# A change to a kernel

A Trainium2 kernel in Tile. Each change is traced through the code before it is run; then its result is given, and at the end why.

## The inputs

From the reference program:

~~~python
kernel_name = 'mk_sandwich_d4_jaxref_r8_61e971'
~~~

The reference program's inputs, by name, type and shape:

~~~text
L0_attn_x: float32 [8, 512, 128]
L0_attn_Wq: float32 [128, 128]
L0_attn_Wk: float32 [128, 128]
L0_attn_Wv: float32 [128, 128]
L0_ffn_W_r: float32 [128, 128]
L0_ffn_W_k: float32 [128, 128]
L0_ffn_W_v: float32 [128, 128]
L0_ffn_mu_r: float32 [128]
L0_ffn_mu_k: float32 [128]
L1_attn_t_k: float32 [128, 128]
L1_attn_t_v: float32 [128, 128]
L1_attn_t_q: float32 [128, 128]
L1_attn_W1: float32 [32, 128]
L1_attn_b1: float32 [32]
L1_attn_W2: float32 [128, 32]
L1_attn_b2: float32 [128]
L1_ffn_w_switch: float32 [128, 8]
L1_ffn_b_switch: float32 [8]
L1_ffn_w1: float32 [8, 128, 512]
L1_ffn_b1: float32 [8, 512]
L1_ffn_w2: float32 [8, 512, 128]
L1_ffn_b2: float32 [8, 128]
L2_attn_W_qkv: float32 [384, 128]
L2_ffn_gate_w: float32 [8, 128]
L2_ffn_ln_w: float32 [128]
L2_ffn_ln_b: float32 [128]
L2_ffn_fc1s: float32 [8, 512, 128]
L2_ffn_b1s: float32 [8, 512]
L2_ffn_fc2s: float32 [8, 128, 512]
L2_ffn_b2s: float32 [8, 128]
L3_attn_Wqkv: float32 [384, 128]
L3_attn_bqkv: float32 [384]
L3_attn_Wout: float32 [128, 128]
L3_attn_bout: float32 [128]
L3_ffn_W1: float32 [4, 128, 512]
L3_ffn_b1: float32 [4, 512]
L3_ffn_W2: float32 [4, 512, 128]
L3_ffn_b2: float32 [4, 128]
L3_ffn_Wu: float32 [128, 1]
L3_ffn_bu: float32 [1]
~~~

## The kernel

This version passes the check below. Parts that the changes do not touch are left out, as marked.

~~~python
from contextlib import ExitStack, contextmanager
import concourse.bass as bass
import concourse.tile as tile
from concourse import mybir
from concourse._compat import with_exitstack
F32 = mybir.dt.float32
I32 = mybir.dt.int32
AF = mybir.ActivationFunctionType
ALU = mybir.AluOpType
AX = mybir.AxisListType
PSUM = bass.MemoryType.PSUM
DRAM = bass.MemoryType.DRAM
P = 128
B = 8
S = 512
D = 128
NJ = S // P
NT = B * NJ
T = B * S
NE = 8
# ... lines 21 to 49 left out
class Ctx:
    def __init__(self, es: ExitStack, tc: tile.TileContext, consts: bass.AP):
# ... lines 52 to 56 left out
        self.dram = pool("dram", 1, space=DRAM)
        self.c = self.keep.tile([P, C_ALL], F32, name="consts_sb", tag="consts_sb")
        nc.sync.dma_start(self.c, consts)
        self.ident = self.c[:, C_ID : C_ID + P]
        self.triu = self.c[:, C_TRIU : C_TRIU + P]
        self.ones = self.keep.tile([P, P], F32, name="ones", tag="ones")
        nc.vector.memset(self.ones, 1.0)
        self.mhalf = self.keep.tile([P, 8], F32, name="mhalf", tag="mhalf")
        nc.vector.memset(self.mhalf, -0.5)
        self.x = [self.keep.tile([P, NJ, D], F32, name=f"x{b}", tag=f"x{b}") for b in range(B)]
# ... lines 67 to 74 stand in the diff
    def layer(self, name, ring=0):
        self.side = bass.opposite_side(self.side)
        self.ring = ring
        self.turn = 0
        with ExitStack() as es:
            self.w = es.enter_context(self.tc.tile_pool(name=name, bufs=2, side=self.side))
            self.ps = es.enter_context(self.tc.tile_pool(name=name + "_ps", bufs=2, space=PSUM))
            if ring:
                es.enter_context(self.tc.manual_schedule())
            yield
    def bank(self, name):
        self.turn += 1
        return self.ps.tile([P, 512], F32, name=name, tag=f"bank{self.turn % self.ring}", bufs=1)
    def tr(self, name):
        return self.bank(name) if self.ring else self.ps.tile([P, 512], F32, name=name, tag="tr")
    def big(self, name):
        return self.ps.tile([P, 2, 512], F32, name=name, tag="s")
    def acc(self, name):
        return self.bank(name) if self.ring else self.ps.tile([P, 512], F32, name=name, tag="o")
    def work(self, shape, name, bufs=2, dtype=F32):
        return self.w.tile(shape, dtype, name=name, tag=name, bufs=bufs)
    def common(self, shape, name, bufs=2, dtype=F32):
        return self.shared.tile(shape, dtype, name=name, tag=name, bufs=bufs)
    def const(self, shape, name, dtype=F32):
        return self.home.tile(shape, dtype, name=name, tag=name)
    def transposed(self, w, name, out=None):
        nc = self.nc
# ... lines 102 to 108 stand in the diff
        for at in range(0, k, 4):
            m = min(4, k - at)
            t = self.tr("wtr")
            for i in range(m):
                nc.tensor.transpose(t[:cols, i * n : (i + 1) * n], raw[:, at + i, :], self.ident[:n, :n])
            nc.vector.tensor_copy(out[:, at * n : (at + m) * n], t[:cols, : m * n])
        return out
    def row(self, v, name):
        t = self.const([P, v.shape[0]], name)
        self.nc.sync.dma_start(t, v.partition_broadcast(P))
        return t
# ... lines 120 to 126 stand in the diff
        for i in range(f // P):
            nc.tensor.transpose(t[:, i * n : (i + 1) * n], raw[:, i * P : (i + 1) * P], self.ident[:n, :n])
        nc.vector.tensor_copy(out.rearrange("p f e -> p (f e)"), t[:, : f // P * n])
        return out
    def stats(self, src):
        nc = self.nc
        st = self.common([P, NJ, 6], "ln_st", bufs=6)
        mv = self.common([P, NJ, 2], "ln_mv", bufs=6)
# ... lines 135 to 140 left out
        rs = self.common([P, NJ], "ln_rs", bufs=6)
        nc.gpsimd.tensor_tensor(rs, ve, self.mhalf[:, :NJ], ALU.pow)
        return mv, rs
    def norm(self, dst, src):
        mv, rs = self.stats(src)
        for j in range(NJ):
            self.nc.vector.tensor_scalar(
# ... lines 148 to 167 stand in the diff
        t = self.tr("flip")
        for j in range(NJ):
            self.nc.tensor.transpose(t[:, j * P : (j + 1) * P], src[:, j, :], self.ident)
# ... lines 171 to 181 stand in the diff
        self.bulk = []
    def add(self, gen):
        self.first.append(gen)
    def add_bulk(self, gen):
        self.bulk.append(gen)
    def step(self, queue, gen):
        try:
            self.credit -= next(gen) or 0.0
        except StopIteration:
            queue.remove(gen)
# ... lines 192 to 197 stand in the diff
    def shorten(self, n):
        while len(self.bulk) > n:
            self.step(self.bulk, self.bulk[0])
    def drain(self, gen=None):
        if gen is not None:
            while gen in self.first:
                self.step(self.first, gen)
# ... lines 205 to 207 left out
class Attention:
    NPAD = 5
    LEAD = 6
    def __init__(self, cx: Ctx):
        self.cx = cx
        self.pads = []
        for i in range(self.NPAD):
            ts = [cx.const([P, NJ, 4, 32], f"pad_{w}{i}") for w in "qkv"]
            for w, t in zip("qkv", ts):
                cx.nc.gpsimd.memset(t, 0.0)
                if w != "q":
                    cx.nc.gpsimd.memset(t[:, :, :, 8:9], 1.0)
            self.pads.append(ts)
    def flipped(self, pad, name):
        cx, nc = self.cx, self.cx.nc
# ... lines 223 to 229 stand in the diff
        nc = self.cx.nc
        qp, kp, vp = self.pads[n % self.NPAD]
        nc.gpsimd.memset(qp[:, :, :, 8:9], 0.0)
        nc.gpsimd.tensor_copy(qp[:, :, :, 0:8], q)
        nc.gpsimd.tensor_copy(kp[:, :, :, 0:8], k)
        nc.gpsimd.tensor_copy(vp[:, :, :, 0:8], v)
    def run(self, n_calls, load, dst, done, scale, bg):
        cx, nc = self.cx, self.cx.nc
        total = NJ * n_calls
        qt, kt, qm, es, os, ots = {}, {}, {}, {}, {}, {}
        def score(g, h):
            n, c = divmod(g, NJ)
            qp = self.pads[n % self.NPAD][0]
            r = slice(32 * h, 32 * h + 32)
            s = cx.bank("at_s")
            nc.tensor.matmul(s, qt[n][r, c * P : (c + 1) * P], kt[n][r, :], start=True, stop=True)
            nc.vector.tensor_reduce(qp[:, c, h, 8:9], s, AX.X, ALU.max, negate=True)
        def weigh(g, h):
            n, c = divmod(g, NJ)
            r = slice(32 * h, 32 * h + 32)
# ... lines 250 to 256 stand in the diff
            if c == 0:
                os[n] = cx.ps.tile([P, S], F32, name="at_o", tag="o", bufs=1)
            vp = self.pads[n % self.NPAD][2]
            e = es.pop(g)
# ... lines 261 to 281 left out
        for g in range(-self.LEAD - 8, total + 2):
# ... lines 283 to 310 left out
            n, c = divmod(g - 1, NJ)
            if c == NJ - 1 and 0 <= n < n_calls:
                finish(n)
# ... lines 314 to 333 stand in the diff
            sb = cx.work([P, 3, D], "l0_qkv")
            nc.scalar.copy(sb.rearrange("p i d -> p (i d)"), ps[:, : 3 * D])
# ... lines 336 to 346 stand in the diff
        qkv = cx.work([P, 3, 4, 32], "l0_in", bufs=3)
        src = scratch[b, j].rearrange("i (h t) (u f) -> i (t u) h f", h=4, u=4)
        for i in range(3):
            nc.sync.dma_start(qkv[:, i], src[i])
        return [qkv[:, i].rearrange("p h (c d) -> p c h d", c=NJ) for i in range(3)]
    def dst(n):
        outs[n] = cx.work([P, 4, NJ, 8], "l0_out", bufs=3)
        return outs[n].rearrange("p h c d -> p c h d")
    def done(n):
        b, j = divmod(n, NJ)
        if j == 0:
            ys[b] = cx.work([P, NJ, D], "l0_y")
        dr = cx.dram.tile([P, D], F32, name=f"l0_o_{b}_{j}", tag=f"l0_o_{b}_{j}")
        nc.sync.dma_start(
            dr.rearrange("(h t) (u f) -> (t u) h f", h=4, u=4), outs.pop(n).rearrange("p h c d -> p h (c d)")
# ... lines 362 to 591 stand in the diff
    top = cx.work([P, n, 1], name + "_top")
    nc.vector.tensor_reduce(top, logits, AX.X, ALU.max)
    ex = cx.work([P, n, NE], name + "_ex")
    nc.vector.tensor_sub(ex, logits, top.to_broadcast([P, n, NE]))
    nc.scalar.activation(ex, ex, AF.Exp)
    inv = cx.work([P, n, 1], name + "_inv")
    nc.vector.tensor_reduce(inv, ex, AX.X, ALU.add)
    nc.vector.reciprocal(inv, inv)
    return top, ex, inv
def listed(cx: Ctx, name, sel, cap):
# ... lines 602 to 606 left out
    for half in range(2):
        ps = cx.acc(name + "_pre_ps")
# ... lines 609 to 619 left out
        first = cx.work([P, 1], name + "_first")
        nc.vector.tensor_copy(first, xs[:, 0:1])
        last = cx.work([P, 1], name + "_last")
# ... lines 623 to 629 left out
        for q in range(4):
            e = 4 * half + q
            r = slice(32 * q, 32 * q + 32)
            for s in range(ns):
                gs = cx.acc(name + "_row_ps")
# ... lines 635 to 644 left out
def as_indices(cx: Ctx, name, idx):
    t = cx.work(list(idx.shape), name, bufs=1, dtype=I32)
    cx.nc.vector.tensor_copy(t, idx)
    return t
def gather(nc, dst, table, idx):
    nc.gpsimd.indirect_dma_start(
        out=dst,
        out_offset=None,
# ... lines 653 to 687 stand in the diff
    nc.vector.tensor_mul(scale, scale, pmax)
    eq = cx.work([P, NT, NE], "l1f_eq")
    e8 = cx.c[:, C_E8 : C_E8 + NE].unsqueeze(1).to_broadcast([P, NT, NE])
    nc.vector.tensor_tensor(eq, logits, top.to_broadcast([P, NT, NE]), ALU.is_equal)
    nc.vector.tensor_mul(eq, eq, e8)
    best = cx.work([P, NT, 1], "l1f_best")
# ... lines 694 to 700 left out
    for e in range(NE):
# ... lines 702 to 710 left out
        xt = cx.work([D, cap], "l1f_xT")
        nc.vector.tensor_copy(xt, t[:, :cap])
        ht = cx.work([P, NF, cap], "l1f_hT")
# ... lines 714 to 741 left out
def l2_attn(cx: Ctx, W_qkv):
    nc = cx.nc
    H = 16
    A = D + H
# ... lines 746 to 750 left out
    for b in range(B):
        _, xt = cx.normed_flipped(b)
# ... lines 753 to 760 left out
        sq = cx.work([P, NJ, 2 * D], "l2a_sq")
# ... lines 762 to 771 left out
    for b in range(B):
        sp, vo = qks[b], vos[b]
        nc.scalar.activation(sp, sp, AF.Ln, bias=1.0)
        kv = cx.acc("l2a_kv_ps")
# ... lines 776 to 780 left out
        qt = cx.work([P, S], "l2a_qT")
        cx.flip(qt, sp[:, :, :D])
        op = cx.big("l2a_o_ps")
        for j in range(NJ):
            at = (j % 2) * A
# ... lines 786 to 789 left out
        for j in range(NJ):
            at = (j % 2) * A
# ... lines 792 to 799 left out
def l2_ffn(cx: Ctx, gate_w, ln_w, ln_b, fc1s, b1s, fc2s, b2s):
    nc = cx.nc
    F = 512
    NF = F // P
    cap = T // NE
    ns = cap // P
    R = D + NE
# ... lines 807 to 810 left out
    b2b = cx.row(b2s.rearrange("e d -> (e d)"), "w2f_b2")
    table = cx.dram.tile([T, R], F32, name="l2f_x", tag="l2f_x")
    summed = cx.dram.tile([T, D], F32, name="l2f_out", tag="l2f_out")
    by_tile = lambda t, b: t[b * S : (b + 1) * S, :].rearrange("(j p) d -> p j d", p=P)
    score = cx.work([P, NE, NT], "l2f_score", bufs=1)
    for b in range(B):
        xn, xt = cx.normed_flipped(b)
        nc.sync.dma_start(by_tile(summed, b), xn)
        ps = cx.acc("l2f_log_ps")
# ... lines 820 to 823 left out
        logits = cx.work([P, NJ, NE], "l2f_logits")
        nc.vector.tensor_copy(logits, ps[:, : NJ * NE].rearrange("p (j e) -> p j e", j=NJ))
        _, ex, inv = softmax_parts(cx, "l2f", logits)
# ... lines 827 to 840 left out
        ps = cx.acc("l2f_count_ps")
# ... lines 842 to 868 left out
    step = 1
# ... lines 870 to 884 left out
    for e in range(NE):
# ... lines 886 to 900 left out
        xt = cx.work([D, cap], "l2f_xT")
        nc.vector.tensor_copy(xt, t)
        ht = cx.work([P, NF, cap], "l2f_hT")
# ... lines 904 to 929 left out
def l3(cx: Ctx, at: Attention, ffn, Wqkv, bqkv, Wout, bout):
    nc = cx.nc
    H = 16
    G = H // 4
    w = cx.transposed(Wqkv, "w3a")
    wo = cx.transposed(Wout, "w3a_o")
    bb = cx.row(bqkv, "w3a_b")
    bo = cx.row(bout, "w3a_bo")
    rope = cx.c[:, C_ROPE : C_ROPE + NJ * 16].rearrange("p (j c d) -> p j c d", j=NJ, c=2)
# ... lines 939 to 947 stand in the diff
        v = vs[b] = cx.work([P, NJ, D], "l3_v")
# ... lines 949 to 955 stand in the diff
            cos = rope[:, j, 0, :].unsqueeze(1).to_broadcast([P, 2 * H, 8])
            lo = rope[:, j, 1, 0:4].unsqueeze(1).to_broadcast([P, 2 * H, 4])
            hi = rope[:, j, 1, 4:8].unsqueeze(1).to_broadcast([P, 2 * H, 4])
            nc.gpsimd.tensor_mul(qk[:, j], r, cos)
            u = cx.work([P, 2 * H, 8], "l3_u")
# ... lines 961 to 967 stand in the diff
            bg.drain(projects[b])
            if b + 1 < B:
                projects[b + 1] = project(b + 1)
                bg.add(projects[b + 1])
        v4 = vs[b].rearrange("p j (h d) -> p j h d", d=8)
        h = slice(4 * g, 4 * g + 4)
        k = slice(H + 4 * g, H + 4 * g + 4)
        return qks[b][:, :, h, :], qks[b][:, :, k, :], v4[:, :, h, :]
    def dst(n):
# ... lines 977 to 980 left out
    def done(n):
        b, g = divmod(n, G)
        if g == G - 1:
            bg.add(residual(b))
    def residual(b):
        yield
        ot = cx.work([P, S], "l3_oT", bufs=1)
        cx.flip(ot, os.pop(b))
        yield 0.5
        ps = cx.acc("l3_out_ps")
# ... lines 991 to 1002 stand in the diff
    projects[0] = project(0)
    bg.add(projects[0])
    ffn.load()
    at.run(B * G, load, dst, done, 8.0**-0.5, bg)
class L3Ffn:
    E, F = 4, 512
    NF = F // P
    def __init__(self, cx: Ctx, W1, b1, W2, b2, Wu, bu, out):
        self.cx = cx
        self.args = W1, b1, W2, b2, Wu, bu
        self.out = out
    def load(self):
        cx, nc = self.cx, self.cx.nc
        E, F, NF = self.E, self.F, self.NF
        W1, b1, W2, b2, Wu, bu = self.args
        self.wu = cx.const([D, 1], "w3f_u")
        nc.sync.dma_start(self.wu, Wu)
        self.nbu = cx.row(bu, "w3f_bu")
        self.b2 = cx.const([E, D], "w3f_b2")
        nc.sync.dma_start(self.b2, b2)
        self.raw_b1 = cx.const([E, F], "w3f_b1raw")
        nc.sync.dma_start(self.raw_b1, b1)
        self.b1c = None
        self.w1 = cx.const([D, E, F], "w3f_1")
        nc.sync.dma_start(self.w1, W1.rearrange("e d f -> d e f"))
        self.w2 = cx.const([P, E, NF, D], "w3f_2")
        for e in range(E):
            nc.sync.dma_start(self.w2[:, e], W2[e].rearrange("(f p) d -> p f d", p=P))
    def head(self, b, bg):
        cx, nc = self.cx, self.cx.nc
        E, F, NF = self.E, self.F, self.NF
# ... lines 1034 to 1046 left out
        xn = cx.work([P, NJ, D], "l3f_xn", bufs=1)
        yield from cx.norm_pieces(xn, cx.x[b])
        xt = cx.work([P, S], "l3f_xT")
        cx.flip(xt, xn)
        yield 0.5
        ps = cx.bank("l3f_u_ps")
# ... lines 1053 to 1072 left out
        ps = cx.bank("l3f_b2_ps")
        for j in range(NJ):
            js = slice(j * P, (j + 1) * P)
# ... lines 1076 to 1080 left out
    def body(self, b, bg, xt, wt, o):
        cx, nc = self.cx, self.cx.nc
        E, NF = self.E, self.NF
        hts = {}
        def hidden(e, f):
            if f == 0:
                hts[e] = cx.work([P, NF, S], "l3f_hT")
            hp = cx.bank("l3f_h_ps")
            nc.tensor.matmul(hp, self.w1[:, e, f * P : (f + 1) * P], xt, start=True, stop=True)
            nc.scalar.activation(hts[e][:, f], hp, AF.Relu, bias=self.b1c[:, f, e : e + 1])
        def result(e, j):
            js = slice(j * P, (j + 1) * P)
# ... lines 1093 to 1112 left out
        cx, nc = self.cx, self.cx.nc
# ... lines 1114 to 1118 left out
def kernel_body(ctx: ExitStack, tc: tile.TileContext, a: dict, out: bass.AP):
    cx = Ctx(ctx, tc, a["consts"])
    nc = tc.nc
    for b in range(B):
# ... lines 1123 to 1146 stand in the diff
    p = np.arange(P)
    c[:, C_ID : C_ID + P] = np.eye(P)
    c[:, C_TRIU : C_TRIU + P] = p[:, None] <= p[None, :]
    same = (p[:, None] // 8) == (p[None, :] // 8)
# ... lines 1151 to 1176 left out
def kernel(**inputs):
# ... lines 1178 to 1183 left out
    args = {
# ... lines 1185 to 1192 left out
~~~

## The check

Each version is built for the chip and then run in the instruction-level simulator with its race detector on. The run must end, and the outputs must be finite and agree with the reference within bounds. A version can fail by a data race, a semaphore race, a deadlock, NaN or inf, wrong values, a read of memory that it has not written, or a refusal by the build. The simulator fills memory that was never written with NaN and refuses most reads of bytes that still belong to an earlier tile. Tile gives a tile its slot at its first write; tiles of one tag take their slots in the order in which the code first writes them, while other ready work may be reordered; a deadlock over slots is found when the kernel is built. The race detector takes semaphore waits and drains, with what follows from them, as order. Queue order serves between TensorE's matmuls and transposes, except in the row-tile case below; on another engine it does not order a compute instruction's write after an earlier compute instruction's read, whatever the distance. It also counts as data races, when nothing orders them, two engines on one PSUM bank and 32-partition quadrant, reads included; two matmuls from different row tiles of one tiling mode into one bank and quadrant; and two Pool instructions in which different Q7 cores both read or both write the same 16 partitions, the cores being counted from each operand's start partition. A wait on an engine's compute instruction covers its earlier compute instructions. Most reads of SBUF or PSUM bytes last written under another tensor's name are refused, padding included.

## Change 1, to the kernel above

~~~diff
--- before.py
+++ after.py
@@ -67,8 +67,8 @@
         self.side = "left"
         self.home = self.keep
     @contextmanager
-    def between(self):
-        with self.tc.tile_pool(name="between", bufs=1) as self.home:
+    def phase(self, name):
+        with self.tc.tile_pool(name=name, bufs=1) as self.home:
             yield
         self.home = self.keep
     @contextmanager
@@ -102,7 +102,7 @@
         rows, cols = w.shape
         n = min(rows, P)
         k = rows // n
-        raw = self.common([P, 3 * P], "raw", bufs=3)[:n, : k * cols].rearrange("p (k c) -> p k c", k=k)
+        raw = self.work([P, 3 * P], "raw", bufs=3)[:n, : k * cols].rearrange("p (k c) -> p k c", k=k)
         nc.sync.dma_start(raw, w.rearrange("(k p) c -> p k c", p=n))
         if out is None:
             out = self.const([cols, rows], name)
@@ -120,7 +120,7 @@
     def columns(self, v, name):
         nc = self.nc
         n, f = v.shape
-        raw = self.common([NE, f], "raw_b")[:n]
+        raw = self.work([NE, f], "raw_b")[:n]
         nc.sync.dma_start(raw, v)
         out = self.const([P, f // P, n], name)
         t = self.tr("col")
@@ -148,20 +148,23 @@
                 dst[:, j, :], src[:, j, :], mv[:, j, 0:1], rs[:, j : j + 1], ALU.subtract, ALU.mult
             )
     def norm_pieces(self, dst, src):
+        nc = self.nc
         mv, rs = self.stats(src)
+        yield 1.6
         yield
-        yield
-        for j in range(NJ):
-            self.nc.vector.tensor_scalar(
-                dst[:, j, :], src[:, j, :], mv[:, j, 0:1], rs[:, j : j + 1], ALU.subtract, ALU.mult
+        off = self.common([P, NJ], "ln_off", bufs=6)
+        nc.vector.scalar_tensor_tensor(off, mv[:, :, 0], -1.0, rs, ALU.mult, ALU.mult)
+        for j in range(NJ):
+            nc.scalar.activation(
+                dst[:, j, :], src[:, j, :], AF.Identity, bias=off[:, j : j + 1], scale=rs[:, j : j + 1]
             )
-        yield
+        yield 0.5
     def add_norm(self, b, src):
-        t = self.common([P, NJ, D], "ln_out")
+        t = self.work([P, NJ, D], "ln_out")
         self.norm(t, src)
         self.nc.gpsimd.tensor_add(self.x[b], self.x[b], t)
     def normed(self, b, bufs=2):
-        xn = self.common([P, NJ, D], "xn", bufs=bufs)
+        xn = self.work([P, NJ, D], "xn", bufs=bufs)
         self.norm(xn, self.x[b])
         return xn
     def flip(self, dst, src):
@@ -171,11 +174,11 @@
         self.nc.scalar.copy(dst, t)
     def normed_flipped(self, b):
         xn = self.normed(b)
-        xt = self.common([P, S], "xnT")
+        xt = self.work([P, S], "xnT")
         self.flip(xt, xn)
         return xn, xt
 class Background:
-    def __init__(self, share=0.0):
+    def __init__(self, share):
         self.share = share
         self.credit = 0.0
         self.first = []
@@ -192,6 +195,10 @@
     def pull(self):
         self.credit = min(self.credit + self.share, 2 * self.share)
         for gen in list(self.first):
+            if self.credit <= 0.0:
+                break
+            self.first.remove(gen)
+            self.first.append(gen)
             self.step(self.first, gen)
         while self.bulk and self.credit > 0.0:
             self.step(self.bulk, self.bulk[0])
@@ -223,7 +230,7 @@
         t = cx.bank(name + "_ps")
         for c in range(NJ):
             nc.tensor.transpose(t[:, c * P : (c + 1) * P], pad[:, c].rearrange("p h d -> p (h d)"), cx.ident)
-        out = cx.work([P, S], name, bufs=4)
+        out = cx.work([P, S], name, bufs=4 if name == "at_k" else 2)
         nc.scalar.copy(out, t)
         return out
     def fill(self, n, q, k, v):
@@ -250,7 +257,7 @@
             s = cx.bank("at_st")
             nc.tensor.matmul(s, kt[n][r, c * P : (c + 1) * P], qm[n][r, :], start=True, stop=True)
             if g not in es:
-                es[g] = cx.work([P, 4, S], "at_e", bufs=3)
+                es[g] = cx.work([P, 4, S], "at_e", bufs=2)
             nc.scalar.activation(es[g][:, h, :], s, AF.Exp, scale=scale)
         def total_up(g):
             n, c = divmod(g, NJ)
@@ -314,20 +321,20 @@
             if is_s or is_t:
                 bg.pull()
         bg.drain()
-def l0_attn(cx: Ctx, at: Attention, Wq, Wk, Wv):
+def l0(cx: Ctx, at: Attention, Wq, Wk, Wv, mix, learn):
     nc = cx.nc
     wt = cx.const([D, 3, D], "w0")
     for i, w in enumerate((Wq, Wk, Wv)):
         cx.transposed(w, f"w0_{i}", wt[:, i, :])
     wt = wt.rearrange("p i d -> p (i d)")
-    xns, scratch, ys, outs, projects = {}, {}, {}, {}, {}
-    bg = Background()
+    xns, scratch, ys, outs, projects, finished = {}, {}, {}, {}, {}, []
+    bg = Background(1.6)
     def project(b):
         xn = xns[b] = cx.work([P, NJ, D], "l0_xn", bufs=4)
         yield from cx.norm_pieces(xn, cx.x[b])
-        xt = cx.common([P, S], "xnT")
+        xt = cx.work([P, S], "l0_xnT", bufs=1)
         cx.flip(xt, xn)
-        yield
+        yield 0.5
         for j in range(NJ):
             ps = cx.acc("l0_qkv_ps")
             nc.tensor.matmul(ps[:, : 3 * D], xt[:, j * P : (j + 1) * P], wt, start=True, stop=True)
@@ -336,11 +343,14 @@
             dr = cx.dram.tile([3, P, D], F32, name=f"l0_qkv_{b}_{j}", tag=f"l0_qkv_{b}_{j}")
             nc.sync.dma_start(dr.rearrange("i p d -> p i d"), sb)
             scratch[b, j] = dr
-            yield
+            yield 0.9
     def load(n):
         b, j = divmod(n, NJ)
         if j == 0:
             bg.drain(projects[b])
+            if b == 0:
+                bg.add(mix.load())
+                bg.add(learn.load())
             if b + 1 < B:
                 projects[b + 1] = project(b + 1)
                 bg.add(projects[b + 1])
@@ -362,230 +372,363 @@
         )
         nc.sync.dma_start(ys[b][:, j, :], dr)
         if j == NJ - 1:
-            bg.add(residual(b))
+            finished.append(b)
+    def residuals():
+        for b in range(B):
+            while b not in finished:
+                yield
+            for _ in range(6):
+                yield
+            yield from residual(b)
+            mix.ready.append(b)
     def residual(b):
         y, xn = ys.pop(b), xns.pop(b)
-        for _ in range(6):
-            yield
         nc.gpsimd.tensor_add(y, y, xn)
         yield
         st = cx.work([P, 6], "l0_st")
         nc.vector.bn_stats(st, y.rearrange("p j d -> p (j d)"))
         mv = cx.work([P, 2], "l0_mv")
         nc.vector.bn_aggr(mv, st)
-        yield
+        yield 0.8
         ps = cx.acc("l0_mean_ps")
         nc.tensor.matmul(ps[:, 0:1], cx.ones, mv[:, 0:1], start=True, stop=True)
-        yield
         mean = cx.work([P, 1], "l0_mean")
         nc.vector.tensor_scalar_mul(mean, ps[:, 0:1], 1.0 / P)
         dev = cx.work([P, 1], "l0_dev")
         nc.vector.tensor_sub(dev, mv[:, 0:1], mean)
         var = cx.work([P, 1], "l0_var")
         nc.vector.scalar_tensor_tensor(var, dev, dev, mv[:, 1:2], ALU.mult, ALU.add)
-        yield
+        yield 0.4
         ps = cx.acc("l0_var_ps")
         nc.tensor.matmul(ps[:, 0:1], cx.ones, var, start=True, stop=True)
-        yield
         ve = cx.work([P, 1], "l0_ve")
         nc.vector.tensor_scalar(ve, ps[:, 0:1], 1.0 / P, EPS, ALU.mult, ALU.add)
         rs = cx.work([P, 1], "l0_rs")
         nc.gpsimd.tensor_tensor(rs, ve, cx.mhalf[:, 0:1], ALU.pow)
-        yield
+        yield 0.2
         nc.vector.tensor_scalar(y, y, mean, rs, ALU.subtract, ALU.mult)
-        yield
-        t = cx.common([P, NJ, D], "ln_out")
+        yield 0.7
+        t = cx.work([P, NJ, D], "l0_ln", bufs=1)
         yield from cx.norm_pieces(t, y)
         nc.gpsimd.tensor_add(cx.x[b], cx.x[b], t)
+        yield
     projects[0] = project(0)
     bg.add(projects[0])
+    for chain in (residuals(), mix.chain(learn), learn.chain(), learn.serve_chain()):
+        bg.add(chain)
     at.run(B * NJ, load, dst, done, 1.0, bg)
-def l0_ffn(cx: Ctx, W_r, W_k, W_v, mu_r, mu_k):
-    nc = cx.nc
-    wr, wk, wv = (cx.transposed(w, f"w0f_{i}") for i, w in enumerate((W_r, W_k, W_v)))
-    mu = cx.const([D, 2], "mu")
-    nc.sync.dma_start(mu[:, 0:1], mu_r.rearrange("(d o) -> d o", o=1))
-    nc.sync.dma_start(mu[:, 1:2], mu_k.rearrange("(d o) -> d o", o=1))
-    nu = cx.const([D, 2], "nu")
-    nc.vector.tensor_scalar(nu, mu, -1.0, 1.0, ALU.mult, ALU.add)
-    for b in range(B):
-        xn = cx.normed(b)
-        xt = cx.work([P, S + 1], "l0f_xT")
-        nc.vector.memset(xt[:, 0:1], 0.0)
+class Mix:
+    def __init__(self, cx: Ctx, W_r, W_k, W_v, mu_r, mu_k):
+        self.cx = cx
+        self.args = W_r, W_k, W_v, mu_r, mu_k
+        self.ready = []
+    def chain(self, learn):
+        for b in range(B):
+            while b not in self.ready:
+                yield
+            yield from self.batch(b)
+            learn.ready.append(b)
+    def load(self):
+        cx, nc = self.cx, self.cx.nc
+        W_r, W_k, W_v, mu_r, mu_k = self.args
+        self.mu = cx.const([D, 2], "mu")
+        nc.sync.dma_start(self.mu[:, 0:1], mu_r.rearrange("(d o) -> d o", o=1))
+        nc.sync.dma_start(self.mu[:, 1:2], mu_k.rearrange("(d o) -> d o", o=1))
+        raws = []
+        for i, w in enumerate((W_r, W_k, W_v)):
+            raws.append(cx.work([P, D], f"l0f_raw{i}", bufs=1))
+            nc.sync.dma_start(raws[-1], w)
+        self.nu = cx.const([D, 2], "nu")
+        yield
+        yield
+        yield
+        nc.vector.tensor_scalar(self.nu, self.mu, -1.0, 1.0, ALU.mult, ALU.add)
+        t = cx.bank("l0f_w_ps")
+        for i in range(3):
+            nc.tensor.transpose(t[:, i * P : (i + 1) * P], raws[i], cx.ident)
+        w = cx.const([P, 3, P], "w0f")
+        nc.scalar.copy(w[:, 0:2, :].rearrange("p i d -> p (i d)"), t[:, : 2 * P])
+        nc.scalar.mul(w[:, 2, :], t[:, 2 * P : 3 * P], 0.5)
+        self.wr, self.wk, self.wv = (w[:, i, :] for i in range(3))
+        yield 0.4
+    def batch(self, b):
+        cx, nc = self.cx, self.cx.nc
+        mu, nu = self.mu, self.nu
+        xn = cx.work([P, NJ, D], "l0f_t")
+        yield from cx.norm_pieces(xn, cx.x[b])
+        xt = cx.work([P, S + 1], "l0f_xT", bufs=1)
+        nc.gpsimd.memset(xt[:, 0:1], 0.0)
         cx.flip(xt[:, 1:], xn)
+        yield 0.5
         mixed = []
         for i in range(2):
-            t = cx.work([P, S], f"l0f_prev{i}")
-            nc.vector.tensor_scalar_mul(t, xt[:, 0:S], nu[:, i : i + 1])
-            m = cx.work([P, S], f"l0f_mix{i}")
-            nc.vector.scalar_tensor_tensor(m, xt[:, 1:], mu[:, i : i + 1], t, ALU.mult, ALU.add)
+            m = cx.work([P, S], f"l0f_mix{i}", bufs=1)
+            nc.vector.tensor_scalar_mul(m, xt[:, 0:S], nu[:, i : i + 1])
+            nc.vector.scalar_tensor_tensor(m, xt[:, 1:], mu[:, i : i + 1], m, ALU.mult, ALU.add)
             mixed.append(m)
+            yield 1.0
         xr, xk = mixed
-        rp = cx.acc("l0f_r_ps")
+        kp = cx.bank("l0f_k_ps")
+        nc.tensor.matmul(kp, self.wk, xk, start=True, stop=True)
+        k = cx.work([P, S], "l0f_k", bufs=1)
+        nc.scalar.activation(k, kp, AF.Relu)
+        yield 0.9
+        nc.scalar.activation(k, k, AF.Square)
+        rp = cx.bank("l0f_r_ps")
         for j in range(NJ):
             js = slice(j * P, (j + 1) * P)
-            nc.tensor.matmul(rp[:, js], xr[:, js], wr, start=True, stop=True)
-        r = cx.work([P, S], "l0f_r")
-        nc.scalar.activation(r, rp, AF.Sigmoid)
-        kp = cx.acc("l0f_k_ps")
-        nc.tensor.matmul(kp, wk, xk, start=True, stop=True)
-        k = cx.work([P, S], "l0f_k")
-        nc.scalar.activation(k, kp, AF.Relu)
-        k2 = cx.work([P, S], "l0f_k2")
-        nc.vector.tensor_mul(k2, k, k)
-        vp = cx.acc("l0f_v_ps")
+            nc.tensor.matmul(rp[:, js], xr[:, js], self.wr, start=True, stop=True)
+        r = cx.work([P, S], "l0f_r", bufs=1)
+        nc.scalar.activation(r, rp, AF.Tanh, scale=0.5)
+        yield 0.9
+        vp = cx.bank("l0f_v_ps")
         for j in range(NJ):
             js = slice(j * P, (j + 1) * P)
-            nc.tensor.matmul(vp[:, js], k2[:, js], wv, start=True, stop=True)
-        o = cx.work([P, NJ, D], "l0f_o")
-        nc.vector.tensor_mul(o.rearrange("p j d -> p (j d)"), r, vp)
-        cx.add_norm(b, o)
-def l1_attn(cx: Ctx, t_k, t_v, t_q, W1, b1, W2, b2):
-    nc = cx.nc
+            nc.tensor.matmul(vp[:, js], k[:, js], self.wv, start=True, stop=True)
+        o = cx.work([P, NJ, D], "l0f_t")
+        nc.vector.scalar_tensor_tensor(o.rearrange("p j d -> p (j d)"), r, 1.0, vp, ALU.add, ALU.mult)
+        yield 0.9
+        t = cx.work([P, NJ, D], "l0f_t")
+        yield from cx.norm_pieces(t, o)
+        nc.gpsimd.tensor_add(cx.x[b], cx.x[b], t)
+        yield
+class Learn:
     H = 32
-    LR = 0.001
-    step = -LR * 2.0 / (S * D)
-    tk, tv, tq = (cx.transposed(w, f"w1a_{i}") for i, w in enumerate((t_k, t_v, t_q)))
-    ntv = cx.const([D, D], "w1a_ntv")
-    nc.vector.tensor_scalar_mul(ntv, tv, -1.0)
-    w1t = cx.transposed(W1, "w1a_w1t")
-    w2t = cx.transposed(W2, "w1a_w2t")
-    w2 = cx.const([D, H], "w1a_w2")
-    nc.sync.dma_start(w2, W2)
-    b1b = cx.row(b1, "w1a_b1")
-    b2b = cx.row(b2, "w1a_b2")
-    xts, after = [], []
-    for b in range(B):
-        xn = cx.normed(b)
-        xt = cx.work([P, S], f"l1a_xT{b}", bufs=1)
-        cx.flip(xt, xn)
-        xts.append(xt)
-    def erf_and_density(a):
-        w = lambda n: cx.work([P, NJ * H], "l1a_" + n)
-        c, x2, p, q = w("c"), w("x2"), w("p"), w("q")
+    RATE = -0.001 * 2.0 / (S * D)
+    def __init__(self, cx: Ctx, route, t_k, t_v, t_q, W1, b1, W2, b2):
+        self.cx = cx
+        self.route = route
+        self.args = t_k, t_v, t_q, W1, b1, W2, b2
+        self.ready = []
+        self.results = {}
+        self.loaded = False
+    def load(self):
+        cx, nc = self.cx, self.cx.nc
+        H = self.H
+        t_k, t_v, t_q, W1, b1, W2, b2 = self.args
+        raw = lambda name, shape: cx.work(shape, "l1a_raw_" + name, bufs=1)
+        k, v, q = (raw(n, [P, D]) for n in "kvq")
+        for t, w in ((k, t_k), (v, t_v), (q, t_q)):
+            nc.sync.dma_start(t, w)
+        w1 = raw("w1", [H, P])
+        nc.sync.dma_start(w1, W1)
+        self.w2 = cx.work([P, H], "l1a_w2")
+        nc.sync.dma_start(self.w2, W2)
+        self.bias = cx.work([P, D + H], "l1a_bias")
+        nc.sync.dma_start(self.bias[:, :D], b2.partition_broadcast(P))
+        nc.sync.dma_start(self.bias[:, D:], b1.partition_broadcast(P))
+        for _ in range(4):
+            yield
+        kv = raw("kv", [P, D])
+        nc.gpsimd.tensor_sub(kv, k, v)
+        w24 = raw("w24", [P, 4, H])
+        nc.gpsimd.tensor_copy(w24, self.w2.unsqueeze(1).to_broadcast([P, 4, H]))
+        yield
+        yield
+        t = cx.bank("l1a_w_ps")
+        nc.tensor.transpose(t[:, 0:P], kv, cx.ident)
+        nc.tensor.transpose(t[:, P : 2 * P], q, cx.ident)
+        nc.tensor.transpose(t[:, 2 * P : 3 * P], w24.rearrange("p i h -> p (i h)"), cx.ident)
+        nc.tensor.transpose(t[:, 3 * P : 3 * P + H], w1, cx.ident[:H, :H])
+        self.kvt = cx.const([P, D], "w1a_kvT")
+        self.qt = cx.const([P, D], "w1a_qT")
+        self.w2t = cx.work([P, D], "l1a_w2t")
+        w1t = raw("w1t", [P, H])
+        for i, (o, n) in enumerate(((self.kvt, D), (self.qt, D), (self.w2t, D), (w1t, H))):
+            nc.scalar.copy(o, t[:, i * P : i * P + n])
+        yield 0.6
+        t = cx.bank("l1a_kk_ps")
+        nc.tensor.matmul(t[:, 0:P], k, k, start=True, stop=True)
+        nc.tensor.matmul(t[:, P : 2 * P], k, q, start=True, stop=True)
+        nc.tensor.matmul(t[:, 2 * P : 2 * P + H], k, w1t, start=True, stop=True)
+        nc.tensor.matmul(t[:, 2 * P + H : 2 * P + 2 * H], q, w1t, start=True, stop=True)
+        self.kk = cx.const([P, 2, D], "w1a_kk")
+        nc.scalar.copy(self.kk.rearrange("p i d -> p (i d)"), t[:, : 2 * P])
+        self.a = cx.work([P, 2, H], "l1a_A")
+        nc.scalar.copy(self.a.rearrange("p i h -> p (i h)"), t[:, 2 * P : 2 * P + 2 * H])
+        self.loaded = True
+        yield 0.8
+    def chain(self):
+        while not self.loaded:
+            yield
+        last = None
+        for b in range(B + 1):
+            while b < B and b not in self.ready:
+                yield
+            last = yield from self.step(b, last)
+    def step(self, b, last):
+        cx, nc = self.cx, self.cx.nc
+        H = self.H
+        Q = NJ * H
+        learns, serves = b < B, b > 0
+        here = slice(0, Q)
+        cols = slice(0 if learns else Q, 2 * Q if serves else Q)
+        n = cols.stop - cols.start
+        bias, a2, w2, w2t = self.bias, self.a, self.w2, self.w2t
+        block = lambda j: slice(j * P, (j + 1) * P)
+        xn = xt = None
+        if learns:
+            xn = cx.work([P, NJ, D], "l1a_xn", bufs=1)
+            yield from cx.norm_pieces(xn, cx.x[b])
+            xt = cx.work([P, S], "l1a_xT")
+            cx.flip(xt, xn)
+            yield 0.5
+        ps = cx.bank("l1a_a_ps")
+        for i, src in ((0, xt), (1, last)):
+            for j in range(NJ if src is not None else 0):
+                at = i * Q + j * H
+                nc.tensor.matmul(ps[:, at : at + H], src[:, block(j)], a2[:, i, :], start=True, stop=True)
+        tile_of = lambda name, bufs=1: cx.work([P, 2 * Q], "l1a_" + name, bufs=bufs)[:, cols]
+        a = tile_of("a")
+        nc.vector.tensor_add(
+            a.rearrange("p (j h) -> p j h", h=H),
+            ps[:, cols].rearrange("p (j h) -> p j h", h=H),
+            bias[:, D:].unsqueeze(1).to_broadcast([P, n // H, H]),
+        )
+        if learns:
+            sq, ex = (cx.work([P, Q], "l1a_" + m, bufs=1) for m in ("sq", "ex"))
+            nc.scalar.activation(sq, a[:, here], AF.Square)
+            nc.scalar.activation(ex, sq, AF.Exp, scale=-0.5)
+        yield 1.6
+        c, x2, p, q = (tile_of(m) for m in ("c", "x2", "p", "q"))
         nc.vector.tensor_scalar(c, a, 0.7071067811865476, 4.0, ALU.mult, ALU.min)
         nc.vector.tensor_scalar_max(c, c, -4.0)
         nc.vector.tensor_mul(x2, c, c)
+        yield 1.2
         nc.vector.tensor_scalar_mul(p, x2, ERF_A[0])
         for v in ERF_A[1:-1]:
             nc.vector.scalar_tensor_tensor(p, p, v, x2, ALU.add, ALU.mult)
         nc.vector.scalar_tensor_tensor(p, p, ERF_A[-1], c, ALU.add, ALU.mult)
+        yield 2.2
         nc.vector.tensor_scalar_mul(q, x2, ERF_B[0])
         for v in ERF_B[1:-1]:
             nc.vector.scalar_tensor_tensor(q, q, v, x2, ALU.add, ALU.mult)
         nc.vector.tensor_scalar_add(q, q, ERF_B[-1])
+        yield 1.4
         nc.vector.reciprocal(q, q)
+        yield 1.7
         nc.vector.tensor_mul(p, p, q)
-        phi = w("phi")
+        phi, h = tile_of("phi"), tile_of("h", 2)
         nc.vector.tensor_scalar(phi, p, 0.5, 0.5, ALU.mult, ALU.add)
-        sq, ex = w("sq"), w("ex")
-        nc.scalar.activation(sq, a, AF.Square)
-        nc.scalar.activation(ex, sq, AF.Exp, scale=-0.5)
-        g = w("g")
-        nc.vector.scalar_tensor_tensor(g, ex, 0.3989422804014327, a, ALU.mult, ALU.mult)
-        nc.vector.tensor_add(g, g, phi)
-        return phi, g
-    def hidden(name, zt, w1t, b1b):
-        ps = cx.acc(name + "_a_ps")
+        nc.vector.tensor_mul(h, a, phi)
+        yield 0.9
+        t = cx.bank("l1a_hT_ps")
+        for i in range(n // Q):
+            nc.tensor.transpose(t[:, i * P : (i + 1) * P], h[:, i * Q : (i + 1) * Q], cx.ident)
+        ht = cx.work([P, 2 * P], "l1a_hT")[:, cols]
+        nc.scalar.copy(ht, t[:, :n])
+        if learns:
+            g = cx.work([P, NJ, H], "l1a_g", bufs=1)
+            gf = g.rearrange("p j h -> p (j h)")
+            nc.vector.scalar_tensor_tensor(gf, ex, 0.3989422804014327, a[:, here], ALU.mult, ALU.mult)
+            nc.vector.tensor_add(gf, gf, phi[:, here])
+        yield 0.5
+        def second(name, src, w, hid):
+            ps = cx.bank(name)
+            for j in range(NJ):
+                r = slice(j * H, (j + 1) * H)
+                nc.tensor.matmul(ps[:, block(j)], src[:, block(j)], w, start=True, stop=False)
+                nc.tensor.matmul(ps[:, block(j)], hid[r, :], w2t[r, :], start=False, stop=True)
+            return ps.rearrange("p (j d) -> p j d", j=NJ)
+        wide = bias[:, :D].unsqueeze(1).to_broadcast([P, NJ, D])
+        if serves:
+            while self.results:
+                yield
+            ps = second("l1q_r_ps", last, self.qt, ht[:, n - P :])
+            o = cx.work([P, NJ, D], "l1q_o", bufs=1)
+            nc.vector.tensor_add(o, ps, wide)
+            self.results[b - 1] = o
+            yield 1.4
+        if not learns:
+            return None
+        ps = second("l1a_r_ps", xt, self.kvt, ht[:, :P])
+        ed = cx.work([P, NJ, D + H], "l1a_ed", bufs=1)
+        nc.vector.tensor_add(ed[:, :, :D], ps, wide)
+        yield 1.4
+        et = cx.work([P, S], "l1a_eT", bufs=1)
+        cx.flip(et, ed[:, :, :D])
+        yield 0.5
+        ps = cx.bank("l1a_d_ps")
+        for j in range(NJ):
+            nc.tensor.matmul(ps[:, j * H : (j + 1) * H], et[:, block(j)], w2, start=True, stop=True)
+        nc.vector.tensor_mul(ed[:, :, D:], ps[:, :Q].rearrange("p (j h) -> p j h", h=H), g)
+        yield 0.8
+        gp = cx.bank("l1a_g_ps")
+        h3 = h[:, here].rearrange("p (j h) -> p j h", h=H)
+        for j in range(NJ):
+            for i in range(4):
+                nc.tensor.matmul(
+                    gp[i * H : (i + 1) * H, :D], h3[:, j, :], ed[:, j, :D], start=(j == 0), stop=(j == NJ - 1)
+                )
+        gs = slice(D, D + H)
+        for j in range(NJ):
+            nc.tensor.matmul(gp[:, gs], xn[:, j, :], ed[:, j, D:], start=(j == 0), stop=(j == NJ - 1))
+        bs = slice(D + H, 2 * D + 2 * H)
+        for j in range(NJ):
+            nc.tensor.matmul(gp[:, bs], cx.ones, ed[:, j, :], start=(j == 0), stop=(j == NJ - 1))
+        gsb = cx.work([P, H], "l1a_G")
+        nc.scalar.mul(gsb, gp[:, gs], self.RATE)
+        self.w2t = cx.work([P, D], "l1a_w2t")
+        nc.vector.scalar_tensor_tensor(self.w2t, gp[:, :D], self.RATE, w2t, ALU.mult, ALU.add)
+        self.bias = cx.work([P, D + H], "l1a_bias")
+        nc.vector.scalar_tensor_tensor(self.bias, gp[:, bs], self.RATE, bias, ALU.mult, ALU.add)
+        yield 2.8
+        t = cx.bank("l1a_up_ps")
+        for i in range(2):
+            nc.tensor.matmul(t[:, i * H : (i + 1) * H], self.kk[:, i, :], gsb, start=True, stop=True)
+        nc.tensor.transpose(t[:, P : P + H], self.w2t[:H, :], cx.ident[:H, :H])
+        self.a = cx.work([P, 2, H], "l1a_A")
+        af = lambda t: t.rearrange("p i h -> p (i h)")
+        nc.vector.tensor_add(af(self.a), af(a2), t[:, : 2 * H])
+        self.w2 = cx.work([P, H], "l1a_w2")
+        nc.scalar.copy(self.w2, t[:, P : P + H])
+        yield 0.6
+        return xt
+    def serve_chain(self):
+        for b in range(B):
+            while b not in self.results:
+                yield
+            yield from self.served(b, self.results[b])
+    def served(self, b, o):
+        cx, nc = self.cx, self.cx.nc
+        t = cx.work([P, NJ, D], "l1q_ln", bufs=1)
+        yield from cx.norm_pieces(t, o)
+        del self.results[b]
+        nc.gpsimd.tensor_add(cx.x[b], cx.x[b], t)
+        yield
+        yield from self.route.batch(b)
+class Route:
+    def __init__(self, cx: Ctx, w_switch, b_switch):
+        nc = cx.nc
+        self.cx = cx
+        self.w = cx.const([D, NE], "w1f_sw")
+        nc.sync.dma_start(self.w, w_switch)
+        self.bias = cx.row(b_switch, "w1f_bsw")
+        self.table = cx.dram.tile([T, D], F32, name="l1f_x", tag="l1f_x")
+        self.moved = cx.dram.tile([T, D], F32, name="l1f_out", tag="l1f_out")
+        self.logits = cx.const([P, NT, NE], "l1f_logits")
+    def by_tile(self, t, b):
+        return t[b * S : (b + 1) * S, :].rearrange("(j p) d -> p j d", p=P)
+    def batch(self, b):
+        cx, nc = self.cx, self.cx.nc
+        xn = cx.work([P, NJ, D], "l1f_xn", bufs=1)
+        yield from cx.norm_pieces(xn, cx.x[b])
+        nc.sync.dma_start(self.by_tile(self.table, b), xn)
+        nc.sync.dma_start(self.by_tile(self.moved, b), xn)
+        xt = cx.work([P, S], "l1f_xnT", bufs=1)
+        cx.flip(xt, xn)
+        yield 0.5
+        ps = cx.acc("l1f_log_ps")
         for j in range(NJ):
             nc.tensor.matmul(
-                ps[:, j * H : (j + 1) * H], zt[:, j * P : (j + 1) * P], w1t, start=True, stop=True
+                ps[:, j * NE : (j + 1) * NE], xt[:, j * P : (j + 1) * P], self.w, start=True, stop=True
             )
-        a = cx.work([P, NJ, H], name + "_a")
         nc.vector.tensor_add(
-            a,
-            ps[:, : NJ * H].rearrange("p (j h) -> p j h", j=NJ),
-            b1b.unsqueeze(1).to_broadcast([P, NJ, H]),
+            self.logits[:, b * NJ : (b + 1) * NJ, :],
+            ps[:, : NJ * NE].rearrange("p (j e) -> p j e", j=NJ),
+            self.bias.unsqueeze(1).to_broadcast([P, NJ, NE]),
         )
-        return a.rearrange("p j h -> p (j h)")
-    def second(name, h, w2t):
-        t = cx.tr(name + "_hT_ps")
-        for j in range(NJ):
-            nc.tensor.transpose(t[:H, j * P : (j + 1) * P], h[:, j * H : (j + 1) * H], cx.ident)
-        ht = cx.work([H, S], name + "_hT")
-        nc.scalar.copy(ht, t[:H, :])
-        ps = cx.acc(name + "_r_ps")
-        for j in range(NJ):
-            js = slice(j * P, (j + 1) * P)
-            nc.tensor.matmul(ps[:, js], ht[:, js], w2t, start=True, stop=True)
-        return ps
-    def by_token(ps, xt, *ws):
-        for j in range(NJ):
-            js = slice(j * P, (j + 1) * P)
-            for i, w in enumerate(ws):
-                nc.tensor.matmul(ps[:, js], xt[:, js], w, start=(i == 0), stop=(i == len(ws) - 1))
-    for b in range(B):
-        xt = xts[b]
-        zb = cx.big("l1a_z_ps")
-        by_token(zb[:, 0], xt, tk)
-        by_token(zb[:, 1], xt, tk, ntv)
-        z = cx.work([P, S], "l1a_z")
-        nc.scalar.copy(z, zb[:, 0])
-        zy = cx.work([P, NJ, D], "l1a_zy")
-        nc.scalar.copy(zy.rearrange("p j d -> p (j d)"), zb[:, 1])
-        ztp = cx.big("l1a_zT_ps")
-        nc.tensor.matmul(ztp[:, 0], tk, xt, start=True, stop=True)
-        zt = cx.work([P, S], "l1a_zT")
-        nc.scalar.copy(zt, ztp[:, 0])
-        nc.gpsimd.tensor_add(zy, zy, b2b.unsqueeze(1).to_broadcast([P, NJ, D]))
-        a = hidden("l1a", zt, w1t, b1b)
-        phi, g = erf_and_density(a)
-        h = cx.work([P, NJ * H], "l1a_h")
-        nc.vector.tensor_mul(h, a, phi)
-        rp = second("l1a", h, w2t)
-        e = cx.work([P, S], "l1a_e")
-        nc.vector.tensor_add(e, rp, zy.rearrange("p j d -> p (j d)"))
-        et = cx.work([P, S], "l1a_eT")
-        cx.flip(et, e.rearrange("p (j d) -> p j d", j=NJ))
-        dp = cx.acc("l1a_d_ps")
-        for j in range(NJ):
-            nc.tensor.matmul(
-                dp[:, j * H : (j + 1) * H], et[:, j * P : (j + 1) * P], w2, start=True, stop=True
-            )
-        da = cx.work([P, NJ * H], "l1a_da")
-        nc.vector.tensor_mul(da, dp[:, : NJ * H], g)
-        gp = cx.acc("l1a_g_ps")
-        old = dict(w1t=w1t, w2=w2, w2t=w2t, b1b=b1b, b2b=b2b)
-        new = {}
-        at = 0
-        grads = (
-            ("w2", lambda j: e[:, j * P : (j + 1) * P], lambda j: h[:, j * H : (j + 1) * H], D, H),
-            ("w2t", lambda j: h[:, j * H : (j + 1) * H], lambda j: e[:, j * P : (j + 1) * P], H, D),
-            ("b2b", lambda j: cx.ones, lambda j: e[:, j * P : (j + 1) * P], P, D),
-            ("w1t", lambda j: z[:, j * P : (j + 1) * P], lambda j: da[:, j * H : (j + 1) * H], D, H),
-            ("b1b", lambda j: cx.ones, lambda j: da[:, j * H : (j + 1) * H], P, H),
-        )
-        places = {}
-        for name, left, right, m, n in grads:
-            places[name] = gp[:m, at : at + n]
-            for j in range(NJ):
-                nc.tensor.matmul(places[name], left(j), right(j), start=(j == 0), stop=(j == NJ - 1))
-            at += n
-        for name, _, _, m, n in grads:
-            t = cx.work([m, n], f"l1a_{name}{b}", bufs=1)
-            nc.vector.scalar_tensor_tensor(t, places[name], step, old[name], ALU.mult, ALU.add)
-            new[name] = t
-        w1t, w2, w2t, b1b, b2b = (new[n] for n in ("w1t", "w2", "w2t", "b1b", "b2b"))
-        after.append((w1t, w2t, b1b, b2b))
-    for b in range(B):
-        xt = xts[b]
-        w1t, w2t, b1b, b2b = after[b]
-        ps = cx.big("l1a_q_ps")
-        by_token(ps[:, 0], xt, tq)
-        nc.tensor.matmul(ps[:, 1], tq, xt, start=True, stop=True)
-        zq = cx.work([P, NJ, D], "l1a_zq")
-        nc.vector.tensor_add(
-            zq, ps[:, 0].rearrange("p (j d) -> p j d", j=NJ), b2b.unsqueeze(1).to_broadcast([P, NJ, D])
-        )
-        zqt = cx.work([P, S], "l1a_zqT")
-        nc.scalar.copy(zqt, ps[:, 1])
-        a = hidden("l1q", zqt, w1t, b1b)
-        h = cx.work([P, NJ * H], "l1q_h")
-        nc.scalar.activation(h, a, AF.Gelu)
-        rp = second("l1q", h, w2t)
-        o = cx.work([P, NJ, D], "l1q_o")
-        nc.vector.tensor_add(o.rearrange("p j d -> p (j d)"), rp, zq.rearrange("p j d -> p (j d)"))
-        cx.add_norm(b, o)
+        yield 0.8
 def softmax_parts(cx: Ctx, name, logits):
     nc = cx.nc
     n = logits.shape[1]
@@ -653,35 +796,16 @@
         in_=table,
         in_offset=bass.IndirectOffsetOnAxis(ap=idx, axis=0),
     )
-def l1_ffn(cx: Ctx, w_switch, b_switch, w1, b1, w2, b2):
+def l1_ffn(cx: Ctx, route, w1, b1, w2, b2):
     nc = cx.nc
     F = 512
     NF = F // P
     cap = T // NE // 2
     ns = cap // P
-    wsw = cx.const([D, NE], "w1f_sw")
-    nc.sync.dma_start(wsw, w_switch)
-    bsw = cx.row(b_switch, "w1f_bsw")
     b1c = cx.columns(b1, "w1f_b1")
     b2b = cx.row(b2.rearrange("e d -> (e d)"), "w1f_b2")
-    table = cx.dram.tile([T, D], F32, name="l1f_x", tag="l1f_x")
-    moved = cx.dram.tile([T, D], F32, name="l1f_out", tag="l1f_out")
-    by_tile = lambda t, b: t[b * S : (b + 1) * S, :].rearrange("(j p) d -> p j d", p=P)
-    logits = cx.work([P, NT, NE], "l1f_logits", bufs=1)
-    for b in range(B):
-        xn, xt = cx.normed_flipped(b)
-        nc.sync.dma_start(by_tile(table, b), xn)
-        nc.sync.dma_start(by_tile(moved, b), xn)
-        ps = cx.acc("l1f_log_ps")
-        for j in range(NJ):
-            nc.tensor.matmul(
-                ps[:, j * NE : (j + 1) * NE], xt[:, j * P : (j + 1) * P], wsw, start=True, stop=True
-            )
-        nc.vector.tensor_add(
-            logits[:, b * NJ : (b + 1) * NJ, :],
-            ps[:, : NJ * NE].rearrange("p (j e) -> p j e", j=NJ),
-            bsw.unsqueeze(1).to_broadcast([P, NJ, NE]),
-        )
+    table, moved, logits = route.table, route.moved, route.logits
+    by_tile = route.by_tile
     top, _, pmax = softmax_parts(cx, "l1f", logits)
     scale = cx.work([P, NT, 1], "l1f_scale", bufs=1)
     nc.vector.reciprocal(scale, pmax)
@@ -939,9 +1063,9 @@
     qks, vs, os, projects = {}, {}, {}, {}
     bg = Background(1.25)
     def project(b):
-        xn = cx.common([P, NJ, D], "xn")
+        xn = cx.work([P, NJ, D], "xn")
         yield from cx.norm_pieces(xn, cx.x[b])
-        xt = cx.common([P, S], "xnT")
+        xt = cx.work([P, S], "xnT")
         cx.flip(xt, xn)
         yield
         qk = qks[b] = cx.work([P, NJ, 2 * H, 8], "l3_qk")
@@ -949,7 +1073,6 @@
         for j in range(NJ):
             ps = cx.acc("l3_qkv_ps")
             nc.tensor.matmul(ps[:, : 3 * D], xt[:, j * P : (j + 1) * P], w, start=True, stop=True)
-            yield
             r = cx.work([P, 2 * H, 8], "l3_r")
             nc.vector.tensor_add(r.rearrange("p h d -> p (h d)"), ps[:, : 2 * D], bb[:, : 2 * D])
             nc.vector.tensor_add(v[:, j, :], ps[:, 2 * D : 3 * D], bb[:, 2 * D :])
@@ -961,7 +1084,7 @@
             nc.vector.tensor_mul(u[:, :, 0:4], r[:, :, 4:8], lo)
             nc.vector.tensor_mul(u[:, :, 4:8], r[:, :, 0:4], hi)
             nc.gpsimd.tensor_add(qk[:, j], qk[:, j], u)
-            yield
+            yield 1.5
     def load(n):
         b, g = divmod(n, G)
         if g == 0:
@@ -991,12 +1114,11 @@
         for j in range(NJ):
             js = slice(j * P, (j + 1) * P)
             nc.tensor.matmul(ps[:, js], ot[:, js], wo, start=True, stop=True)
-        yield 1.1
         y = cx.work([P, NJ, D], "l3_y", bufs=1)
         nc.vector.tensor_add(
             y, ps.rearrange("p (j d) -> p j d", j=NJ), bo.unsqueeze(1).to_broadcast([P, NJ, D])
         )
-        t = cx.common([P, NJ, D], "ln_out")
+        t = cx.work([P, NJ, D], "ln_out")
         yield from cx.norm_pieces(t, y)
         nc.gpsimd.tensor_add(cx.x[b], cx.x[b], t)
         bg.add(ffn.head(b, bg))
@@ -1123,24 +1245,21 @@
         nc.sync.dma_start(cx.x[b], a["L0_attn_x"][b].rearrange("(j p) d -> p j d", p=P))
     at = Attention(cx)
     of = lambda layer, *names: [a[f"{layer}_{n}"] for n in names]
-    ffn = L3Ffn(cx, *of("L3_ffn", "W1", "b1", "W2", "b2", "Wu", "bu"), out)
-    runs = (
-        lambda: l0_attn(cx, at, *of("L0_attn", "Wq", "Wk", "Wv")),
-        lambda: l0_ffn(cx, *of("L0_ffn", "W_r", "W_k", "W_v", "mu_r", "mu_k")),
-        lambda: l1_attn(cx, *of("L1_attn", "t_k", "t_v", "t_q", "W1", "b1", "W2", "b2")),
-        lambda: l1_ffn(cx, *of("L1_ffn", "w_switch", "b_switch", "w1", "b1", "w2", "b2")),
-        lambda: l2_attn(cx, *of("L2_attn", "W_qkv")),
-        lambda: l2_ffn(cx, *of("L2_ffn", "gate_w", "ln_w", "ln_b", "fc1s", "b1s", "fc2s", "b2s")),
-        lambda: l3(cx, at, ffn, *of("L3_attn", "Wqkv", "bqkv", "Wout", "bout")),
-    )
-    with cx.layer("layer0", ring=7):
-        runs[0]()
-    with cx.between():
-        for n in range(1, 6):
-            with cx.layer(f"layer{n}"):
-                runs[n]()
-    with cx.layer("layer6", ring=7):
-        runs[6]()
+    route = Route(cx, *of("L1_ffn", "w_switch", "b_switch"))
+    with cx.phase("first"), cx.layer("layers0to3", ring=7):
+        mix = Mix(cx, *of("L0_ffn", "W_r", "W_k", "W_v", "mu_r", "mu_k"))
+        learn = Learn(cx, route, *of("L1_attn", "t_k", "t_v", "t_q", "W1", "b1", "W2", "b2"))
+        l0(cx, at, *of("L0_attn", "Wq", "Wk", "Wv"), mix, learn)
+    with cx.phase("second"):
+        with cx.layer("layer3"):
+            l1_ffn(cx, route, *of("L1_ffn", "w1", "b1", "w2", "b2"))
+        with cx.layer("layer4"):
+            l2_attn(cx, *of("L2_attn", "W_qkv"))
+        with cx.layer("layer5"):
+            l2_ffn(cx, *of("L2_ffn", "gate_w", "ln_w", "ln_b", "fc1s", "b1s", "fc2s", "b2s"))
+    with cx.phase("third"), cx.layer("layers6to7", ring=7):
+        ffn = L3Ffn(cx, *of("L3_ffn", "W1", "b1", "W2", "b2", "Wu", "bu"), out)
+        l3(cx, at, ffn, *of("L3_attn", "Wqkv", "bqkv", "Wout", "bout"))
 def _constants():
     import numpy as np
     c = np.zeros((P, C_ALL), np.float32)
~~~

### Trace

1. The diff, in order.
- `between` becomes `phase(name)`. `raw`, `raw_b`, `ln_out`, `xn` and `xnT` move from `common` to `work`.
- `norm_pieces` uses ScalarE with a new `ln_off` (`bufs=6`) and charged yields.
- `pull` stops at zero credit and rotates. `at_q`-like tags go from 4 buffers to 2, and `at_e` from 3 to 2.
- `l0` runs five chains on ring 7: `project`, `residuals`, `Mix`, `Learn`, and `served` with `Route`.
- `l1_ffn` takes `route.table`, `route.moved` and `route.logits`. `l3` loses some yields and phases are regrouped.

2. `norm_pieces`. `off = -mean*rs`, then Identity gives `rs*src + off`, which is the old value. `bias` and `scale` are [P,1] SBUF operands, and the Trainium skill (ScalarE) allows per-partition operands for both. `off` is written by VectorE before use under its own name. Legal and equal.

3. Ring banks. With `bufs=1` per bank tag, does a generator yield while holding a bank? In `Learn.step`, `l1a_a_ps` is read by `tensor_add` before `yield 1.6`. `second` is followed at once by the add into `o` or `ed[:, :, :D]`. `gp` is read by `nc.scalar.mul` and two VectorE instructions before `yield 2.8`. `l0_mean_ps` and `l0_var_ps` lost the yield between matmul and read. `while self.results: yield` stands before the bank is asked for. No new bank is held across a yield. Seven ring banks plus `at_o` are eight.

4. Accumulation in `gp`. At j=0 the four `gp[i*32:(i+1)*32, :128]` starts go to four different quadrants; j=1..3 accumulate there. `gp[:, 128:160]` and `gp[:, 160:320]` start only after earlier groups end. The Trainium skill (PSUM) says `first_mm` clears bits, not data, so finished columns stay. 320 fp32 columns fit in 512. Sound.

5. Row tiles in `second`. For j=0 a K=128 matmul opens block 0, then `hid[0:32]` with `w2t[0:32]` adds from row tile 0. For j=1 a K=128 matmul precedes `hid[32:64]`. Do row tiles 0 and 32 write one bank unordered? They are never adjacent: a matmul using all 128 rows stands between, overlapping the row groups of both. Queue order with that full-array matmul gives 0, full, 32. The same alternation holds to j=3 at rows 96. This closes if the detector follows order transitively; it is the riskiest PSUM access.

6. `Learn` algebra. `raw_k` is t_k. Old `a = x k^T W1^T + b1`; new `A0 = k.T @ w1t`, the same. G = x^T da. The update adds `(k^T k) G` and `(k.T q)^T G = q^T k G`, both as the old W1 update implies. `w2t` is four stacked copies of W2^T, and the four quadrants update all copies. `self.w2` is transposed back from `w2t[:H]`. `bias` is b2 then b1, matching `ed` = e then da. Serving b-1 in step b uses weights captured after update b-1. At b=8, `cols` is 128:256, n=128 and `ht[:, n - P:]` starts at 0. Values agree.

7. `Mix`. sigmoid(z) = 0.5(1+tanh(z/2)); the 0.5 is in `w[:, 2, :]`, and `(r+1)*vp` completes it. Square after Relu replaces the product. In-place `m` has exact overlap, with each element read at its own address. One PSUM input per VectorE instruction throughout. Equal.

8. Versioned tags. `l1a_w2t`, `l1a_bias`, `l1a_A` and `l1a_w2` have 2 buffers: version b is last read in step b, where b+1 is written, and b-1 ended in step b-1. `l1a_xT` of batch b is read in steps b and b+1; b+2 reuses its slot later. `l1q_o` has one buffer, guarded by `results`, deleted only after the normalising reads are emitted. `l0f_t` cycles xn, o, t; each third tile meets a finished one. `ln_mv` has 6 buffers against five chains, each holding one.

9. `at_e` at 2: `finish` uses g-1, so weights of g and g-1 appear to be the live pair. The exact order in lines 283 to 310, and the qm tag, are left out.

10. Starvation. Tag `l0_y` has 2 buffers, so `ys[b+2]` is first written in `done(4b+8)`. `finished.append(b)` occurs at g=16b+16 and that write at g=16b+36, a window of 20 trips. The residual's last read of `y` is on its fourteenth step. Does rotation deliver 14 steps in time? If one pull per g is all there is, credit is 20*1.6 = 32. That would put the read after the slot's next write in emission order, a possible slot deadlock under `manual_schedule`. Against it, early chains wait at zero cost, and lines 283 to 310 may hold further pulls per head. The printed trailing `if is_s or is_t: bg.pull()` does not settle the number. It stays open.

11. Final drain. Chains wait on one another, so stepping only `first[0]` would spin. Lines 205 to 207 are left out; a loop on `pull` rotates and ends. `drain(projects[b])` names one generator that waits on no other.

12. `Route`. `logits` lies in `keep` since `Route` is built before any phase, and `table` and `moved` are written for all eight batches before `bg.drain()` ends. `l1_ffn` reads the same names. `w1f_sw` is loaded there too. `mix.load` is added at n=0, well before residual 0. Closed.

13. Weighing. No certain fault was found. The row-tile writes in `second` are closed by the full-array matmul between them. The main remaining risk is a slot deadlock on `l0_y` or `l0_xn` if pulls are scarce, and it turns on unseen lines. The forecast is a pass, with a deadlock as the likeliest failure.

Verdict before the run: it passes the check (chance of passing: 60 in 100).

### Result

The version failed with a data race.

~~~text
PsumBankConflict: PSUM bank conflict (core 0): PE WRITE(l1a_r_ps_2242) and the earlier PE WRITE(l1a_r_ps_2242) both use PSUM bank 2, partitions 0-31, and nothing orders them: the earlier instruction is PE instruction #704 and engine PE is only synchronized with PE instructions through #690. PSUM collision: two Tensor Engine matmuls from different row tiles (stationary operands at SBUF partitions 0 and 32, tiling mode 32x128) write the same PSUM bank quadrant (partitions 0-127 and 0-127) without ordering. The PE array runs different row tiles of one tiling mode concurrently; on trn2 this is NRT error 1004 (PSUM_COLLISION) at 4 or more fp32 columns per matmul and silently wrong sums at 1-2 columns.
Prior Instruction I-2244 :  PE Matmult wait:S[Activation_49]>=258 out=[dt.float32@l1a_r_ps_2242_set:[[512, 128], [1, 128]]] in=[dt.float32@l1a_w2t_420_set:[[128, 32], [1, 128]], dt.float32@l1a_hT_2207_set:[[256, 32], [1, 128]]] start_tensor_calc=False stop_tensor_calc=True tile_size=(32, 128) tile_position=(0, 0) 
Current Instruction I-2246 :  PE Matmult out=[dt.float32@l1a_r_ps_2242_set+128:[[512, 128], [1, 128]]] in=[dt.float32@l1a_w2t_420_set+4096:[[128, 32], [1, 128]], dt.float32@l1a_hT_2207_set+8192:[[256, 32], [1, 128]]] start_tensor_calc=False stop_tensor_calc=True tile_size=(32, 128) tile_position=(32, 0) 
~~~

## Trying a fix

The message pairs two writes into one `l1a_r_ps` bank: #704 (I-2244), row tile (0, 0), and I-2246, row tile (32, 0), output +128. They are the `hid[r, :]`, `w2t[r, :]` matmuls for j=0 and j=1; +4096 is 32*128 and +8192 is 32*256. Both write all four quadrants. Step 5 took the 128-row matmul between them for order, but PE is synchronized only through #690. The change's stacked `hid[r, :]` line sets this off, for j=2, j=3 and `l1q_r_ps` too. A repair needs one row tile per bank. Using all 128 rows of `hid` against a block-diagonal copy of `w2t` does that without extra banks; the copy can borrow the `l1a_eT` slot, free until the error is flipped.

~~~diff
--- before.py
+++ after.py
@@ -624,10 +624,14 @@
             nc.vector.tensor_add(gf, gf, phi[:, here])
         yield 0.5
+        w2d = cx.work([P, S], "l1a_eT", bufs=1)
+        nc.gpsimd.memset(w2d, 0.0)
+        for j in range(NJ):
+            r = slice(j * H, (j + 1) * H)
+            nc.scalar.copy(w2d[r, block(j)], w2t[r, :])
         def second(name, src, w, hid):
             ps = cx.bank(name)
             for j in range(NJ):
-                r = slice(j * H, (j + 1) * H)
                 nc.tensor.matmul(ps[:, block(j)], src[:, block(j)], w, start=True, stop=False)
-                nc.tensor.matmul(ps[:, block(j)], hid[r, :], w2t[r, :], start=False, stop=True)
+                nc.tensor.matmul(ps[:, block(j)], hid, w2d[:, block(j)], start=False, stop=True)
             return ps.rearrange("p (j d) -> p j d", j=NJ)
         wide = bias[:, :D].unsqueeze(1).to_broadcast([P, NJ, D])
~~~

Every matmul in `second` now spans 128 rows, so no two row tiles meet in its bank. Zeros outside block j leave only that block's 32 products, and each block still closes before the next start. The SBUF total is unchanged: `w2d` is last read before `et` takes the slot. The remaining risk is a later race or wrong value hidden by this first stop; the build got through, so slot deadlock weighs less. A pass is more likely than not. Chance of passing: 75 in 100.

The patched version passed the check.

The run confirms that `second` passes with full-height `hid` against `w2d`; nothing was run on a chip. The patch cures the fault: no 32-row product remains there, in `l1a_r_ps` or `l1q_r_ps`. It gives up the 32-row tiles and adds a memset and four ScalarE copies per step. "A repair needs one row tile per bank" is too strong: a wait between the products would also order them. No other printed place needs mending.

## Why change 1 failed

The deciding rule stands in the check: queue order serves between TensorE's matmuls and transposes, "except in the row-tile case below", which is two matmuls from different row tiles of one tiling mode into one bank and quadrant, and disjoint columns did not lift it here. The Trainium skill's PSUM page leaves that order to software and reports the error, or silently wrong sums, on silicon. Whether a full-array matmul in between separates the two on the chip stays unclear. Before the change, `ht` was [H, S], so every product with `w2t` started at partition 0.

The trace in hindsight. Step 5 reached the exact place and closed it wrongly: "Queue order with that full-array matmul gives 0, full, 32." It hung the closing on "if the detector follows order transitively", while the check counts waits and drains as order. The printed wait of I-2244 stands on the earlier of the two matmuls and I-2246 prints none, so neither orders the pair. Step 13 repeated the false closing.

Step 10's deadlock did not occur: a deadlock over slots is found at build, and the failing version reached the simulator. The patch touches no `l0_y` line, and the patched version passed.

To carry over. When a change slices both matmul operands at different start partitions, such as 0, 32, 64 and 96, check that products from different row tiles of one tiling mode do not write one PSUM bank and quadrant without a wait or a drain between them; disjoint columns or a full-array matmul in between did not count as order here.
